# Decoder layer: segmented self-attention, cross-attention and routed expert feed-forward with layernorms

A Trainium2 kernel in raw Bass, and a series of changes to it. Each change is traced through the code, then its result is given.

The first part runs batches through a software pipeline: each iteration has six steps, and in a step the tensor engine computes scores, transposes probabilities, multiplies by the values for units of earlier steps, and runs projection jobs from `JOBS`, each with its own batch lag. The jobs alternate between the two halves of `ps_m`; `computed` tells the Activation or Vector engine that a result is ready, and `taken` tells the tensor engine that the half is free. The second part routes rows to experts and loops over `NTILE` tiles, with `xgT`, `hs`, `hT` and `ys` double-buffered and a ring of `XR` = 4 slots for gathered rows, biases and stores. In these two loops, cross-engine orders, and most same-engine ones, are explicit semaphores whose targets are computed from the batch or tile index by `Signal.at`.

## The inputs

The reference program's inputs, by name, type and shape:

~~~text
x: float32 [16, 256, 256]
ctx_1024: float32 [16, 77, 256]
L0_attn_W_qkv: float32 [256, 768]
L0_attn_W_out: float32 [256, 256]
L0_xattn_Wq: float32 [256, 256]
L0_xattn_bq: float32 [256]
L0_xattn_Wk: float32 [256, 256]
L0_xattn_bk: float32 [256]
L0_xattn_Wv: float32 [256, 256]
L0_xattn_bv: float32 [256]
L0_xattn_Wo: float32 [256, 256]
L0_xattn_bo: float32 [256]
L0_ffn_router_w: float32 [256, 14]
L0_ffn_w1: float32 [14, 256, 512]
L0_ffn_b1: float32 [14, 512]
L0_ffn_w2: float32 [14, 512, 256]
L0_ffn_b2: float32 [14, 256]
~~~

## The kernel

This version passes the check below. Parts that the changes do not touch are left out, as marked.

~~~python
from contextlib import ExitStack
import concourse.bass as bass
import numpy as np
from concourse import mybir
P = 128
F32 = mybir.dt.float32
U32 = mybir.dt.uint32
I32 = mybir.dt.int32
ALU = mybir.AluOpType
ACT = mybir.ActivationFunctionType
AX = mybir.AxisListType.X
EPS = 1e-5
class Signal:
    def __init__(self, sem, per, unit=1):
        self.sem, self.per, self.unit = sem, per, unit
    def at(self, b, k=None):
        k = self.per - 1 if k is None else k
        return (b * self.per + (k + 1)) * self.unit
def wait(eng, sig, b, k=None):
    if isinstance(b, int) and b < 0:
        return
    eng.wait_ge(sig.sem, sig.at(b, k))
def decoder_layer(nc, x, ctx_in, w_qkv, w_out, wq, bq, wk, bk, wv, bv, wo, bo, router_w, w1, b1, w2, b2, out):
    B, S, D = x.shape
    K2 = ctx_in.shape[1]
    E, _, F = w1.shape
    H = 16
    DH = D // H
    SEG = 128
    NSEG = S // SEG
    KEYS = SEG // 2
    KC = D // P
    FC = F // P
    HH = H // KC
    NT = B * S // P
    TPB = S // P
    NTILE = NT + E - 1
    SCALE = float(DH) ** -0.5
    CH = -(-HH * K2 // P)
    LASTROWS = HH * K2 - (CH - 1) * P
# ... lines 41 to 45 left out
    with ExitStack() as top:
        def alloc(stack, name, shape, dt=F32):
            return stack.enter_context(nc.sbuf_tensor(name, shape, dt))
        def psum(name, shape):
            return top.enter_context(nc.psum_tensor(name, shape, F32))
        def signal(name, per, unit=1):
            return Signal(top.enter_context(nc.semaphore(name)), per, unit)
# ... lines 53 to 59 left out
        logits = alloc(top, "logits", [P, NT, E])
        ident = alloc(top, "ident", [P, P])
        ones = alloc(top, "ones", [P, P])
        b1t = alloc(top, "b1t", [P, E * FC])
        eps = alloc(top, "eps", [P, 1])
        neg_half = alloc(top, "neg_half", [P, 1])
        with ExitStack() as part1:
            def sb1(name, shape, dt=F32):
                return alloc(part1, name, shape, dt)
            wqkv_s = sb1("wqkv_s", [P, KC, 3 * D])
            wout_s = sb1("wout_s", [P, KC, D])
            wT = sb1("wT", [P, 4, KC, D])
            router_s = sb1("router_s", [P, KC, E])
            bq_s = sb1("bq_s", [P, KC])
            bk_s = sb1("bk_s", [P, KC])
            bv_s = sb1("bv_s", [P, KC])
            bo_s = sb1("bo_s", [P, D])
            kmask = sb1("kmask", [P, HH])
            vmask = sb1("vmask", [P, CH, 64])
            xs = sb1("xs", [P, TPB, D])
            xres = sb1("xres", [P, TPB, D])
            xT = sb1("xT", [P, KC, S])
            xkT = sb1("xkT", [P, KC, NSEG, 2, KEYS])
            qT = sb1("qT", [P, KC, S])
            kT = sb1("kT", [P, KC, NSEG, KEYS])
# ... lines 85 to 115 left out
        NG = NT * E
        XR = 4
        with ExitStack() as part2:
            def sb2(name, shape, dt=F32):
                return alloc(part2, name, shape, dt)
# ... lines 121 to 166 left out
        x2_dram = nc.dram_tensor("x2_rows", (B * S, D), F32, kind="Internal").ap()
# ... lines 168 to 179 left out
        UN = {"a": 2, "x": 4}
# ... lines 181 to 193 left out
        JN = {"xT": 2, "q": 2, "k": 1, "v": 2, "oa": 2, "x1T": 2, "ctxT": 1, "kx": 1, "qx": 2, "vx": 3, "ox": 2,
# ... lines 195 to 217 left out
        table_ready = signal("table_ready", 1)
        f_names = ("idx_g_made", "idx_s_made", "xgT_done", "xgT_copied", "h_done", "h_copied", "hT_done", "gelu_done", "y_done",
                   "bias_added", "res_done", "st3_done", "mv3_done", "ve3_done", "rs3_done", "ln3_done")
        f = {n: signal(n, 1) for n in f_names}
        gathered = [signal(f"gathered{m}", 1, 16) for m in range(XR)]
        b2_loaded = [signal(f"b2_loaded{m}", 1, 16) for m in range(XR)]
        stored = [signal(f"stored{m}", 1, 16) for m in range(XR)]
        def wait_ring(eng, ring, g, m, behind=0):
            wait(eng, ring[(m - behind) % XR], g + (m - behind) // XR)
        def exists(b):
            return not isinstance(b, int) or 0 <= b < B
        JOBS = [
            [("ctxT", 0, 2), ("ox", 0, 3), ("kx", 0, 2), ("x1T", 1, 2)],
            [("qx", 0, 2), ("qx", 1, 2)],
            [("ox", 1, 3), ("vx", 0, 2), ("vx", 1, 2), ("vx", 2, 2)],
            [("oa", 0, 1), ("x2T", 0, 3), ("xT", 0, 0), ("xT", 1, 0), ("rt", 0, 3)],
            [("oa", 1, 1), ("q", 0, 0), ("q", 1, 0), ("k", 0, 0)],
            [("x2T", 1, 3), ("v", 0, 0), ("v", 1, 0), ("x1T", 0, 1), ("rt", 1, 3)],
        ]
        FLAT = [j for step in JOBS for j in step]
        assert len(FLAT) % 2 == 0
        UNITS = [("a", 0), ("a", 1), ("x", 0), ("x", 1), ("x", 2), ("x", 3)]
        LAG = {"a": 1, "x": 2}
        LAST_LAG = 3
        FIRST_FULL = LAST_LAG + 1
        def job_before(n, i):
            for back in range(2, 4 * len(FLAT), 2):
                m, it = (n - back) % len(FLAT), i + (n - back) // len(FLAT)
                if exists(it - FLAT[m][2]):
                    return FLAT[m][0], FLAT[m][1], it - FLAT[m][2]
            return None
        def unit_at(n, i):
            it = i + n // 6
            kind, k = UNITS[n % 6]
            return kind, k, it - LAG[kind], (n % 6) % 2
        def unit_before(n, i, by):
            for back in range(by, 24, by):
                u = unit_at(n - back, i)
                if exists(u[2]):
                    return u[:3]
            return None
        def wait_for(eng, signals, event):
            if event is not None:
                wait(eng, signals[event[0]], event[2], event[1])
        def bank_of(n):
            return ps_m[:, n % 2, 0:256]
        def jobs_of(step, i):
            start = sum(len(s) for s in JOBS[:step])
            for n, (job, k, lag) in enumerate(JOBS[step], start):
                if exists(i - lag):
                    yield n, job, k, i - lag
        block = top.enter_context(nc.Block())
        DVE_LEXP, DVE_ONEHOT, POOL2 = 3, 7, 4
        out_rows = out.rearrange("b s d -> (b s) d")
        def tail_of_part1(eng):
            for sig in part1_signals:
                wait(eng, sig, B - 1)
        N_LOADS = 12
        def for_tiles(eng, one, extra):
            first, last = 2 * XR, (NTILE - 2) // XR * XR
            for j in range(first):
                one(j, j // XR, j % XR)
            with eng.Fori(first // XR, last // XR) as g:
                for m in range(XR):
                    one(g * XR + m, g, m)
            for j in range(last, NTILE + extra):
                one(j, j // XR, j % XR)
# ... lines 285 to 291 left out
        def settled(eng):
            eng.sem_inc(carried.sem, 1)
        def sp_iteration(sp, i):
            p, a, c, z = i, i - 1, i - 2, i - 3
            if exists(a):
                wait(sp, taken["oa"], a - 1, 1)
                sp.dma_start(xres[:], x_tiles(a)).then_inc(xres_loaded.sem, 16)
                wait(sp, computed["ctxT"], a - 1)
                sp.dma_start(ctx_s[0:K2, :], row_of(ctx_in, a)).then_inc(ctx_loaded.sem, 16)
            if exists(z):
# ... lines 302 to 305 left out
            if not isinstance(i, int) or i < B - 1:
                wait(sp, computed["xT"], p)
                sp.dma_start(xs[:], x_tiles(p + 1)).then_inc(x_loaded.sem, 16)
        def row_of(t, b):
# ... lines 310 to 312 left out
        def x_tiles(b):
            return row_of(x, b).rearrange("(t p) d -> p t d", p=P)
# ... lines 315 to 327 left out
            sp.dma_start(d1, s1.rearrange("(c p) f -> p c f", p=P)).then_inc(experts_loaded.sem, 16)
            sp.dma_start(d2, s2.rearrange("(c p) d -> p c d", p=P)).then_inc(experts_loaded.sem, 16)
        @block.sync
        def _(sp):
            def load(dst, src):
                sp.dma_start(dst, src).then_inc(w_loaded.sem, 16)
            sp.dma_start(xs[:], x_tiles(0)).then_inc(x_loaded.sem, 16)
            load(wqkv_s[:], w_qkv.rearrange("(c p) n -> p c n", p=P))
            for n, w in enumerate((wq, wk, wv, wo)):
                raw = w_raw[n // 2][:, n % 2, 0:KC * D].rearrange("p (c d) -> p c d", c=KC)
                load(raw, w.rearrange("(c p) d -> p c d", p=P))
            load(wout_s[:], w_out.rearrange("(c p) n -> p c n", p=P))
            load(router_s[:], router_w.rearrange("(c p) n -> p c n", p=P))
            for dst, src in ((bq_s, bq), (bk_s, bk), (bv_s, bv)):
                with nc.allow_non_contiguous_dma("a bias of 256 values, by partition"):
                    load(dst[:], src.rearrange("(c p) -> p c", p=P))
            load(bo_s[:], bo.rearrange("(a d) -> a d", a=1).to_broadcast([P, D]))
            load(oTa[0:E * FC, 0, 0:P], b1.rearrange("e (c p) -> (e c) p", p=P))
            early = E - (B - 1 - FIRST_FULL)
            for i in range(FIRST_FULL):
                sp_iteration(sp, i)
                if i < early:
                    load_experts(sp, i)
            with sp.Fori(FIRST_FULL, B - 1) as i:
                sp_iteration(sp, i)
                load_experts(sp, i - (FIRST_FULL - early))
            for i in range(B - 1, B + LAST_LAG):
                sp_iteration(sp, i)
            sp.wait_ge(table_ready.sem, 2)
            def b2_load(j, g, m):
                e = sp.value_load(e_i[0:1, j:j + 1] if isinstance(j, int) else e_i[0:1, bass.ds(j, 1)],
                                  min_val=0, max_val=E - 1)
                wait(sp, f["bias_added"], j - XR)
                src = b2[bass.ds(e, 1), :].to_broadcast([P, D])
                sp.dma_start(b2r[:, m, :], src).then_inc(b2_loaded[m].sem, 16)
            for_tiles(sp, b2_load, 0)
        def transpose(dst, src):
            return nc.tensor.transpose(dst, src, ident[:])
        def pe_scores(pe, n, i):
            kind, k, b, par = unit_at(n, i)
            if not exists(b):
                return
            wait_for(pe, sub_done, unit_before(n, i, 1))
            if kind == "a":
                wait(pe, taken["q"], b)
                wait(pe, kblk_made, b)
                for h in range(KC):
                    last = nc.tensor.matmul(ps_s[:, h, :], qT[:, h, k * SEG:(k + 1) * SEG],
                                            kblk[:, h, k].rearrange("p h k -> p (h k)"), start=True, stop=True)
            else:
                wait(pe, taken["qx"], b)
                wait(pe, kxblk_made, b)
                t, h = k // 2, k % 2
                for q in range(2):
                    last = nc.tensor.matmul(ps_s[:, q, 0:4 * K2], qxT[:, h, t * P:(t + 1) * P],
                                            kxblk[:, h, 4 * q:4 * q + 4].rearrange("p h k -> p (h k)"),
                                            start=True, stop=True)
            last.then_inc(sc_done[kind].sem, 1)
        def pe_probT(pe, n, i):
            kind, k, b, par = unit_at(n, i)
            if not exists(b):
                return
            wait(pe, exp_done[kind], b, k)
            wait_for(pe, pT_copied, unit_before(n, i, 1))
            width = H * KEYS if kind == "a" else HH * K2
            for c in range(-(-width // P)):
                cols = min(P, width - c * P)
                last = transpose(ps_t[0:cols, c // 4, (c % 4) * P:(c % 4) * P + P],
                                 prob[:, par, c * P:c * P + cols])
            last.then_inc(pT_done[kind].sem, 1)
        def pe_attend(pe, n, i):
            kind, k, b, par = unit_at(n, i)
            if not exists(b):
                return
            wait_for(pe, norm_done, unit_before(n, i, 1))
            wait(pe, spread_done[kind], b, k)
            for h in range(KC if kind == "a" else 1):
                last = transpose(ps_r[:, h * P:(h + 1) * P],
                                 rden_s[:, par, h * HH:(h + 1) * HH].rearrange("p h d -> p (h d)"))
            last.then_inc(r_done[kind].sem, 1)
            wait(pe, pT_copied[kind], b, k)
            if kind == "a":
                wait(pe, taken["v"], b)
                for pair in range(H // 2):
                    g, h = pair % 4, pair // 4
                    last = nc.tensor.matmul(ps_o[32 * g:32 * g + 32, h * P:(h + 1) * P],
                                            vA[:, k, 32 * pair:32 * pair + 32],
                                            probT[:, par, pair * P:(pair + 1) * P], start=True, stop=True)
            else:
                wait(pe, taken["vx"], b)
                h = k % 2
                for part in range(2):
                    for g in range(HH // 2):
                        c = 2 * g * K2 // P + part
                        rows = LASTROWS if c == CH - 1 else P
                        off = 32 * (g - G0[c])
                        last = nc.tensor.matmul(ps_o[32 * g:32 * g + 32, 0:P], vX[0:rows, c, h, off:off + 32],
                                                probT[0:rows, par, c * P:(c + 1) * P],
                                                start=(part == 0), stop=(part == 1))
            last.then_inc(pv_done[kind].sem, 1)
        def pe_job(pe, n, job, k, b, i):
            dst = bank_of(n)
            wait_for(pe, taken, job_before(n, i))
            def project(lhs, rhs, dst=dst, width=D):
                for c in range(KC):
                    last = nc.tensor.matmul(dst[:, 0:width], lhs(c), rhs(c), start=(c == 0), stop=(c == KC - 1))
                return last
# ... lines 435 to 452 left out
            elif job == "q":
                wait(pe, taken["xT"], b)
                last = project(lambda c: wqkv_s[:, c, cols], lambda c: xT[:, c, :])
            elif job == "k":
# ... lines 457 to 459 left out
            elif job == "v":
                wait(pe, taken["xT"], b)
                last = project(lambda c: xkT[:, c, k].rearrange("p w k -> p (w k)"),
                               lambda c: wqkv_s[:, c, 2 * D:3 * D])
# ... lines 464 to 466 left out
            elif job == "qx":
                wait(pe, taken["x1T"], b)
                last = project(lambda c: wT[:, 0, c, cols], lambda c: x1T[:, c, :])
            elif job == "kx":
                wait(pe, taken["ctxT"], b)
                for h in range(KC):
                    last = project(lambda c: wT[:, 1, c, h * P:(h + 1) * P],
                                   lambda c: ctxT3[:, c].rearrange("p r k -> p (r k)")[:, 0:P], dst[:, h * P:], P)
            elif job == "vx":
                wait(pe, taken["ctxT"], b)
                for m, ch in enumerate(range(2 * k, min(2 * k + 2, CH))):
                    off = ch * P % K2
                    last = project(
                        lambda c: ctxT3[:, c].rearrange("p r k -> p (r k)")[:, off:off + P],
                        lambda c: wT[:, 2, c].rearrange("p (h j) -> p h j", h=KC)[:, :, 32 * G0[ch]:32 * G0[ch] + 64],
                        dst[:, m * P:], P)
            elif job == "ox":
                wait(pe, norm_done["x"], b, 2 * k + 1)
                last = project(lambda c: oTx[:, c, cols], lambda c: wT[:, 3, c, :])
            elif job == "rt":
                wait(pe, taken["x2T"], b, k)
                last = project(lambda c: x2T[:, c, cols], lambda c: router_s[:, c, :], dst, E)
            last.then_inc(computed[job].sem, 1)
        def pe_iteration(pe, i):
            for s in range(6):
                pe_scores(pe, s, i)
                pe_probT(pe, s - 1, i)
                pe_attend(pe, s - 2, i)
                for n, job, k, b in jobs_of(s, i):
                    pe_job(pe, n, job, k, b, i)
        @block.tensor
        def _(pe):
            pe.wait_ge(w_loaded.sem, 16 * N_LOADS)
            pe.wait_ge(consts_ready.sem, 1)
            for n in range(4):
                raw = w_raw[n // 2][:, n % 2, 0:KC * D].rearrange("p (c d) -> p c d", c=KC)
                ps = (ps_s, ps_t)[n // 2][:, n % 2, :]
                for c in range(KC):
                    for r in range(KC):
                        last = transpose(ps[:, c * D + r * P:c * D + (r + 1) * P], raw[:, r, c * P:(c + 1) * P])
            nc.tensor.transpose(ps_o[:, 0:E * FC], oTa[0:E * FC, 0, 0:P],
                                ident[0:E * FC, 0:E * FC]).then_inc(wT_ready.sem, 1)
# ... lines 509 to 518 left out
            nc.tensor.matmul(ps_s[:, 0, 0:NG], tri[:], hot, start=True, stop=True)
            nc.tensor.matmul(ps_s[:, 1, 0:NG], ones[:], hot, start=True, stop=True).then_inc(counts_done.sem, 1)
            pe.wait_ge(entry_done.sem, 1)
            for t in range(NT):
# ... lines 523 to 528 left out
            def gathered_rows(j, g, m):
                wait_ring(pe, gathered, g, m)
                wait(pe, f["xgT_copied"], j - 2)
                for c in range(KC):
                    last = transpose(ps_or[:, m % 2, c * P:(c + 1) * P], xg[:, m, c * P:(c + 1) * P])
                last.then_inc(f["xgT_done"].sem, 1)
            def expert_of(j):
                return pe.value_load(e_i[0:1, j:j + 1] if isinstance(j, int) else e_i[0:1, bass.ds(j, 1)],
                                     min_val=0, max_val=E - 1)
            def one(j, g, m):
                if not isinstance(j, int) or 1 <= j <= NTILE:
                    wait(pe, f["h_copied"], j - 1)
                    wait(pe, f["gelu_done"], j - 3)
                    for c in range(FC):
                        last = transpose(ps_t[:, (m - 1) % 2, c * P:(c + 1) * P],
                                         hs[:, (m - 1) % 2, c * P:(c + 1) * P])
                    last.then_inc(f["hT_done"].sem, 1)
                if not isinstance(j, int) or j < NTILE:
                    e = expert_of(j)
                    wait(pe, f["xgT_copied"], j)
                    wait(pe, f["h_copied"], j - 2)
                    for c in range(KC):
                        last = nc.tensor.matmul(ps_s[:, m % 2, :], xgT[:, m % 2, c * P:(c + 1) * P],
                                                w1s[:, bass.ds(e, 1), c, :].rearrange("p a f -> p (a f)"),
                                                start=(c == 0), stop=(c == KC - 1))
                    last.then_inc(f["h_done"].sem, 1)
                if not isinstance(j, int) or j + 1 < NTILE:
                    gathered_rows(j + 1, g + (m + 1) // XR, (m + 1) % XR)
# ... lines 557 to 567 left out
        def act_probT(act, n, i):
            kind, k, b, par = unit_at(n, i)
            if not exists(b):
                return
            wait(act, pT_done[kind], b, k)
            wait_for(act, pv_done, unit_before(n, i, 2))
            if kind == "a":
                last = nc.scalar.copy(probT[:, par, :], ps_t[:].rearrange("p b n -> p (b n)"))
            else:
                nc.scalar.copy(probT[:, par, 0:512], ps_t[:, 0, :])
                last = nc.scalar.copy(probT[0:LASTROWS, par, 512:640], ps_t[0:LASTROWS, 1, 0:P])
            last.then_inc(pT_copied[kind].sem, 1)
        def act_spread(act, n, i):
            kind, k, b, par = unit_at(n, i)
            if not exists(b):
                return
            heads = H if kind == "a" else HH
            wait(act, rec_done[kind], b, k)
            wait_for(act, r_done, unit_before(n, i, 2))
            nc.scalar.copy(rden_s[:, par, 0:heads],
                           rden[:, par, 0:heads, None].to_broadcast([P, heads, DH])).then_inc(
                               spread_done[kind].sem, 1)
        def act_rden(act, n, i):
            kind, k, b, par = unit_at(n, i)
            if not exists(b):
                return
            wait(act, r_done[kind], b, k)
            wait_for(act, norm_done, unit_before(n, i, 1))
            width = KC * P if kind == "a" else P
            nc.scalar.copy(r_s[:, 0:width], ps_r[:, 0:width]).then_inc(r_copied[kind].sem, 1)
        def act_exp(act, n, i):
            kind, k, b, par = unit_at(n, i)
            if not exists(b):
                return
            width = H * KEYS if kind == "a" else HH * K2
            wait(act, sub_done[kind], b, k)
            nc.scalar.activation(prob[:, par, 0:width], prob[:, par, 0:width], ACT.Exp,
                                 scale=SCALE).then_inc(exp_done[kind].sem, 1)
        def act_take(act, n, job, k, b):
            src = bank_of(n)
            wait(act, computed[job], b, k)
            pair = src.rearrange("p (c n) -> p c n", c=KC)
            cols = slice(k * P, (k + 1) * P)
            if job == "xT":
                wait(act, computed["q"], b - 1)
                wait(act, computed["v"], b - 1)
                nc.scalar.copy(xT[:, :, cols], pair)
                grid = pair.rearrange("p c (r o k e) -> p c r o k e", o=2, k=8, e=2)
                dst = xkT[:, :, k].rearrange("p c w (r o k) -> p c w r o k", o=2, k=8)
                for o in range(2):
                    for c in range(KC):
                        keys = grid[:, c, None, :, o, :, o].to_broadcast([P, 2, SEG // 32, 8])
                        last = nc.scalar.copy(dst[:, c, :, :, o, :], keys)
            elif job == "q":
                wait(act, sc_done["a"], b - 1)
                last = nc.scalar.copy(qT[:, k, :], src)
            elif job == "k":
                wait(act, kblk_made, b - 1)
                last = nc.scalar.copy(kT[:].rearrange("p c s k -> p (c s k)"), src)
            elif job == "v":
                wait(act, pv_done["a"], b - 1)
                dst = vA[:, k, :].rearrange("p (g o d) -> p g o d", o=2, d=DH)
                s4 = src.rearrange("p (g o d) -> p g o d", o=2, d=DH)
                for o in range(2):
                    rows = slice(o * KEYS, (o + 1) * KEYS)
                    last = nc.scalar.copy(dst[rows, :, o, :], s4[rows, :, o, :])
            elif job == "x1T":
                wait(act, computed["qx"], b - 1)
                last = nc.scalar.copy(x1T[:, :, cols], pair)
            elif job == "ctxT":
                wait(act, computed["kx"], b - 1)
                wait(act, computed["vx"], b - 1)
                for c in range(KC):
                    last = nc.scalar.copy(ctxT3[:, c], pair[:, c, None, 0:K2].to_broadcast([P, 3, K2]))
            elif job == "kx":
                wait(act, kxblk_made, b - 1)
                for c in range(KC):
                    last = nc.scalar.activation(kxT[:, c, :], pair[:, c, 0:K2], ACT.Identity, bias=bk_s[:, c:c + 1])
            elif job == "qx":
                wait(act, sc_done["x"], b - 1)
                last = nc.scalar.activation(qxT[:, k, :], src, ACT.Identity, bias=bq_s[:, k:k + 1])
            elif job == "x2T":
                wait(act, computed["rt"], b - 1, k)
                last = nc.scalar.copy(x2T[:, :, cols], pair)
            elif job == "rt":
                t = b * TPB + k
                dst = logits[:, t, :] if isinstance(t, int) else logits[:, bass.ds(t, 1), :].rearrange("p a e -> p (a e)")
                last = nc.scalar.copy(dst, src[:, 0:E])
            last.then_inc(taken[job].sem, 1)
        BY_DVE = ("oa", "ox", "vx")
        def act_iteration(act, i):
            for s in range(6):
                act_probT(act, s - 1, i)
                act_rden(act, s - 2, i)
                act_spread(act, s - 1, i)
                mine = [j for j in jobs_of(s, i) if j[1] not in BY_DVE]
                for j in mine[:1]:
                    act_take(act, *j)
                act_exp(act, s, i)
                for j in mine[1:]:
                    act_take(act, *j)
        @block.scalar
        def _(act):
            act.wait_ge(wT_ready.sem, 1)
            for n in range(4):
                ps = (ps_s, ps_t)[n // 2][:, n % 2, :]
                nc.scalar.copy(wT[:, n].rearrange("p c d -> p (c d)"), ps)
            nc.scalar.copy(b1t[:], ps_o[:, 0:E * FC]).then_inc(wT_drained.sem, 1)
            act.wait_ge(consts_ready.sem, 1)
            loop_batches(act, act_iteration)
            act.wait_ge(dve2.sem, DVE_LEXP)
            nc.scalar.activation(lexp[:].rearrange("p t e -> p (t e)"), tmp_a[:].rearrange("p t e -> p (t e)"),
                                 ACT.Exp).then_inc(exp2_done.sem, 1)
            act.wait_ge(table_ready.sem, 2)
            def rows_copy(j, m):
                wait(act, f["xgT_done"], j)
                wait(act, f["h_done"], j - 2)
                nc.scalar.copy(xgT[:, m % 2, :], ps_or[:, m % 2, 0:D]).then_inc(f["xgT_copied"].sem, 1)
            def one(j, g, m):
                if not isinstance(j, int) or 1 <= j <= NTILE:
                    e = act.value_load(e_i[0:1, j - 1:j] if isinstance(j, int) else e_i[0:1, bass.ds(j - 1, 1)],
                                       min_val=0, max_val=E - 1)
                    wait(act, f["hT_done"], j - 1)
                    wait(act, f["y_done"], j - 3)
                    for c in range(FC):
                        last = nc.scalar.activation(hT[:, (m - 1) % 2, c, :],
                                                    ps_t[:, (m - 1) % 2, c * P:(c + 1) * P], ACT.Gelu,
                                                    bias=b1t[:, bass.ds(e * FC + c, 1)])
                    last.then_inc(f["gelu_done"].sem, 1)
                if not isinstance(j, int) or j + 1 < NTILE:
                    rows_copy(j + 1, m + 1)
            rows_copy(0, 0)
            for_tiles(act, one, 1)
        def unit_views(kind, par):
            if kind == "a":
                return (ps_s[:].rearrange("p b (h k) -> p (b h) k", k=KEYS),
                        prob[:, par, :].rearrange("p (h k) -> p h k", k=KEYS), H, mx[:, par, :],
                        mx[:, par, :, None].to_broadcast([P, H, KEYS]))
            return (ps_s[:, :, 0:4 * K2].rearrange("p b (h k) -> p b h k", k=K2),
                    prob[:, par, 0:HH * K2].rearrange("p (b h k) -> p b h k", b=2, k=K2), HH,
                    mx[:, par, 0:HH].rearrange("p (b h) -> p b h", b=2),
                    mx[:, par, 0:HH].rearrange("p (b h) -> p b h", b=2)[:, :, :, None].to_broadcast([P, 2, 4, K2]))
        def dve_softmax(dve, n, i):
            kind, k, b, par = unit_at(n, i)
            if not exists(b):
                return
            s, p, _, m, mb = unit_views(kind, par)
            wait(dve, sc_done[kind], b, k)
            nc.vector.tensor_reduce(m, s, axis=AX, op=ALU.max).then_inc(max_done[kind].sem, 1)
            wait(dve, max_done[kind], b, k)
            wait_for(dve, pT_done, unit_before(n, i, 2))
            nc.vector.tensor_tensor(p, s, mb, ALU.subtract).then_inc(sub_done[kind].sem, 1)
        def dve_denominator(dve, n, i):
            kind, k, b, par = unit_at(n, i)
            if not exists(b):
                return
            heads, width = (H, KEYS) if kind == "a" else (HH, K2)
            wait(dve, exp_done[kind], b, k)
            nc.vector.tensor_reduce(den[:, par, 0:heads],
                                    prob[:, par, 0:heads * width].rearrange("p (h k) -> p h k", k=width),
                                    axis=AX, op=ALU.add).then_inc(sum_done[kind].sem, 1)
            wait(dve, sum_done[kind], b, k)
            wait_for(dve, spread_done, unit_before(n, i, 2))
            nc.vector.reciprocal(rden[:, par, 0:heads], den[:, par, 0:heads]).then_inc(rec_done[kind].sem, 1)
        def dve_normalise(dve, n, i):
            kind, k, b, par = unit_at(n, i)
            if not exists(b):
                return
            wait(dve, pv_done[kind], b, k)
            wait(dve, r_copied[kind], b, k)
            if kind == "a":
                wait(dve, computed["oa"], b - 1, k)
                last = nc.vector.tensor_tensor(oTa[:, :, k * SEG:(k + 1) * SEG],
                                               ps_o[:, 0:256].rearrange("p (c n) -> p c n", c=KC),
                                               r_s[:].rearrange("p (c n) -> p c n", c=KC), ALU.mult)
            else:
                t, h = k // 2, k % 2
                wait(dve, computed["ox"], b - 1, t)
                last = nc.vector.tensor_tensor(oTx[:, h, t * P:(t + 1) * P], ps_o[:, 0:P], r_s[:, 0:P], ALU.mult)
            last.then_inc(norm_done[kind].sem, 1)
        def dve_take(dve, n, job, k, b):
            src = bank_of(n)
            wait(dve, computed[job], b, k)
            if job == "vx":
                wait(dve, pv_done["x"], b - 1)
                chunks = slice(2 * k, min(2 * k + 2, CH))
                m = chunks.stop - chunks.start
                nc.vector.tensor_tensor(vX[:, chunks], src[:, 0:m * P].rearrange("p (c h j) -> p c h j", c=m, h=KC),
                                        vmask[:, chunks, None, :].to_broadcast([P, m, KC, 64]),
                                        ALU.mult).then_inc(taken[job].sem, 1)
                return
            which = 1 if job == "oa" else 2
            s = sums(which, k)
            q = 2 * (which - 1) + k
            if job == "oa":
                wait(dve, xres_loaded, b)
                add = xres[:, k, :]
            else:
                wait(dve, x1r_made, b)
                add = x1r[:, k, :]
            nc.vector.tensor_tensor(s[:], src, add, ALU.add).then_inc(taken[job].sem, 1)
            wait(dve, taken[job], b, k)
            nc.vector.bn_stats(st[:, q, :], s[:]).then_inc(stats_done[which].sem, 1)
            wait(dve, stats_done[which], b, k)
            wait(dve, eps_added[which], b - 1, k)
            settled(dve)
            nc.vector.bn_aggr(mv[:, q, :], st[:, q, :]).then_inc(mean_done[which].sem, 1)
        def sums(which, k):
            return ((sum1, sum1b), (sum2, sum2b))[which - 1][k]
        def dve_layernorm(dve, which, k, b):
            if not exists(b):
                return
            q = 2 * (which - 1) + k
            wait(dve, rstd_done[which], b, k)
            if which == 1:
                wait(dve, computed["x1T"], b - 1, 1)
                wait(dve, x1r_made, b - 1)
                dst = x1
            else:
                wait(dve, computed["x2T"], b - 1, k)
                wait(dve, x2_stored[k], b - 1)
                dst = x2s
            nc.vector.tensor_scalar(dst[:, k, :], sums(which, k)[:], mv[:, q, 0:1], rstd[:, q:q + 1],
                                    ALU.subtract, ALU.mult).then_inc(ln_done[which].sem, 1)
        def dve_iteration(dve, i):
            for s in range(6):
                dve_denominator(dve, s - 1, i)
                dve_softmax(dve, s, i)
                if s in (4, 5):
                    dve_layernorm(dve, 1, s - 4, i - 1)
                if s in (1, 3):
                    dve_layernorm(dve, 2, s // 2, i - 3)
                dve_normalise(dve, s - 2, i)
                for n, job, k, b in jobs_of(s, i):
                    if job in BY_DVE:
                        dve_take(dve, n, job, k, b)
        @block.vector
        def _(dve):
            nc.vector.memset(vA[:].rearrange("p s d -> p (s d)"), 0.0)
            nc.vector.memset(eps[:], EPS)
            nc.vector.memset(neg_half[:], -0.5).then_inc(dve2.sem, 1)
            dve.wait_ge(wT_ready.sem, 2)
            dve.wait_ge(w_loaded.sem, 16 * N_LOADS)
            nc.vector.tensor_tensor(bo_s[:], ps_m[:, 0, 0:D], bo_s[:], ALU.add).then_inc(bo_ready.sem, 1)
            dve.wait_ge(consts_ready.sem, 1)
            loop_batches(dve, dve_iteration)
            chain = [1]
            def link(ins):
                chain[0] += 1
                ins.then_inc(dve2.sem, 1)
                dve.wait_ge(dve2.sem, chain[0])
                return chain[0]
# ... lines 820 to 867 left out
            nc.vector.tensor_tensor(entry[:, :, 1, :], entry[:, :, 2, :],
                                    gate[:, :, None].to_broadcast([P, NT, NTILE]), ALU.mult).then_inc(
                                        entry_done.sem, 1)
            for t in range(NT):
                if t >= 4:
                    dve.wait_ge(hot_used.sem, t - 3)
                nc.vector.tensor_scalar(hot_r[:, t % 4, :], iota_r[:], row_f[:, t:t + 1], None,
                                        ALU.is_equal).then_inc(hot_done.sem, 1)
            dve.wait_ge(hot_used.sem, NT)
            link(nc.vector.tensor_copy(table[:].rearrange("p c j -> p (c j)"), ps_m[:, 0, 0:3 * NTILE]))
            link(nc.vector.tensor_scalar(table[:, 2, :], table[:, 2, :], -float(B * S), float(B * S),
                                         ALU.mult, ALU.add))
            nc.vector.tensor_tensor(table[:, 2, :], table[:, 2, :], table[:, 0, :], ALU.add).then_inc(
                table_ready.sem, 1)
            dve.wait_ge(table_ready.sem, 2)
            def one(j, g, m):
                if not isinstance(j, int) or 2 <= j <= NTILE + 1:
                    q, r = (m - 2) % 2, (m - 2) % XR
                    wait(dve, f["y_done"], j - 2)
                    wait_ring(dve, b2_loaded, g, m, 2)
                    nc.vector.tensor_tensor(yb[:, q, :], ps_m[:, q, 0:D], b2r[:, r, :], ALU.add).then_inc(
                        f["bias_added"].sem, 1)
                    wait(dve, f["bias_added"], j - 2)
                    gates = (table[:, 1, j - 2:j - 1] if isinstance(j, int)
                             else table[:, 1, bass.ds(j - 2, 1)])
                    nc.vector.scalar_tensor_tensor(ys[:, q, :], yb[:, q, :], gates, xg[:, r, :], ALU.mult,
                                                   ALU.add).then_inc(f["res_done"].sem, 1)
                    wait(dve, f["res_done"], j - 2)
                    nc.vector.bn_stats(st3[:, q, :], ys[:, q, :]).then_inc(f["st3_done"].sem, 1)
                    wait(dve, f["st3_done"], j - 2)
                    settled(dve)
                    nc.vector.bn_aggr(mv3[:, q, :], st3[:, q, :]).then_inc(f["mv3_done"].sem, 1)
                if not isinstance(j, int) or j < NTILE:
                    wait(dve, f["h_done"], j)
                    wait(dve, f["hT_done"], j - 2)
                    nc.vector.tensor_copy(hs[:, m % 2, :], ps_s[:, m % 2, :]).then_inc(f["h_copied"].sem, 1)
                if not isinstance(j, int) or 2 <= j <= NTILE + 1:
                    q, r = (m - 2) % 2, (m - 2) % XR
                    wait(dve, f["rs3_done"], j - 2)
                    wait_ring(dve, stored, g, m, 2 + XR)
                    nc.vector.tensor_scalar(yo[:, r, :], ys[:, q, :], mv3[:, q, 0:1], rs3[:, q:q + 1],
                                            ALU.subtract, ALU.mult).then_inc(f["ln3_done"].sem, 1)
            for_tiles(dve, one, 3)
        def pool_rstd(pool, which, k, b):
            if not exists(b):
                return
            q = 2 * (which - 1) + k
            wait(pool, mean_done[which], b, k)
            wait(pool, ln_done[which], b - 1, k)
            nc.gpsimd.tensor_tensor(ve[:, q:q + 1], mv[:, q, 1:2], eps[:], ALU.add).then_inc(eps_added[which].sem, 1)
            wait(pool, eps_added[which], b, k)
            nc.gpsimd.tensor_tensor(rstd[:, q:q + 1], ve[:, q:q + 1], neg_half[:], ALU.pow).then_inc(
                rstd_done[which].sem, 1)
        def pool_iteration(pool, i):
            p, a, c, z = i, i - 1, i - 2, i - 3
            pool_rstd(pool, 2, 0, z)
            if exists(c):
                wait(pool, taken["kx"], c)
                wait(pool, sc_done["x"], c - 1)
                for h in range(KC):
# ... lines 928 to 931 left out
            if exists(c):
                wait(pool, ln_done[1], c)
                wait(pool, taken["ox"], c - 1)
                nc.gpsimd.tensor_tensor(x1r[:], x1[:], bo_s[:, None, :].to_broadcast([P, TPB, D]),
                                        ALU.add).then_inc(x1r_made.sem, 1)
# ... lines 937 to 1004 left out
            def one(j, g, m):
                if not isinstance(j, int) or j >= 3:
                    r = (m - 3) % XR
                    wait_ring(pool, stored, g, m, 3 + XR)
                    nc.gpsimd.tensor_copy(idx_s[:, r:r + 1], column(2, j - 3)).then_inc(f["idx_s_made"].sem, 1)
                    wait(pool, f["ln3_done"], j - 3)
                    wait(pool, f["idx_s_made"], j - 3)
                    settled(pool)
                    nc.gpsimd.indirect_dma_start(out_rows, bass.IndirectOffsetOnAxis(ap=idx_s[:, r:r + 1], axis=0),
                                                 yo[:, r, :], None, bounds_check=B * S - 1,
                                                 oob_is_err=False).then_inc(stored[r].sem, 16)
                if not isinstance(j, int) or 2 <= j <= NTILE + 1:
                    q = (m - 2) % 2
                    wait(pool, f["mv3_done"], j - 2)
                    wait(pool, f["ln3_done"], j - 4)
                    nc.gpsimd.tensor_tensor(ve3[:, q:q + 1], mv3[:, q, 1:2], eps[:], ALU.add).then_inc(f["ve3_done"].sem, 1)
                    wait(pool, f["ve3_done"], j - 2)
                    nc.gpsimd.tensor_tensor(rs3[:, q:q + 1], ve3[:, q:q + 1], neg_half[:], ALU.pow).then_inc(
                        f["rs3_done"].sem, 1)
                if not isinstance(j, int) or j + 2 < NTILE:
                    gather(j + 2, g + (m + 2) // XR, (m + 2) % XR)
# ... lines 1026 to 1030 left out
_INS = ["x", "ctx_1024", "L0_attn_W_qkv", "L0_attn_W_out", "L0_xattn_Wq", "L0_xattn_bq", "L0_xattn_Wk",
        "L0_xattn_bk", "L0_xattn_Wv", "L0_xattn_bv", "L0_xattn_Wo", "L0_xattn_bo", "L0_ffn_router_w", "L0_ffn_w1",
        "L0_ffn_b1", "L0_ffn_w2", "L0_ffn_b2"]
def kernel(**inputs):
# ... lines 1035 to 1038 left out
    for name in _INS:
        a = np.ascontiguousarray(inputs[name])
        arrays[f"in_{name}"] = a
        args.append(nc.dram_tensor(f"in_{name}", a.shape, mybir.dt.from_np(a.dtype), kind="ExternalInput").ap())
    shape = inputs["x"].shape
    args.append(nc.dram_tensor("out", shape, mybir.dt.float32, kind="ExternalOutput").ap())
# ... lines 1045 to 1048 left out
~~~

## The check

Each version is built for the chip and then run in the instruction-level simulator with its race detector on. The run must end, and the outputs must be finite and agree with the reference within bounds. A version can fail by a data race (a PSUM bank conflict among them), a semaphore race, a deadlock, NaN or inf, wrong values, a read of memory that it has not written, or a refusal by the build. The simulator fills memory that was never written with NaN and refuses most reads of bytes that still belong to an earlier tile.

## Change 1, to the kernel above

~~~diff
--- before.py
+++ after.py
@@ -69,7 +69,7 @@
             wqkv_s = sb1("wqkv_s", [P, KC, 3 * D])
             wout_s = sb1("wout_s", [P, KC, D])
             wT = sb1("wT", [P, 4, KC, D])
-            router_s = sb1("router_s", [P, KC, E])
+            router_s = sb1("router_s", [P, KC, 64])
             bq_s = sb1("bq_s", [P, KC])
             bk_s = sb1("bk_s", [P, KC])
             bv_s = sb1("bv_s", [P, KC])
@@ -227,13 +227,17 @@
         def exists(b):
             return not isinstance(b, int) or 0 <= b < B
         JOBS = [
-            [("ctxT", 0, 2), ("ox", 0, 3), ("kx", 0, 2), ("x1T", 1, 2)],
-            [("qx", 0, 2), ("qx", 1, 2)],
-            [("ox", 1, 3), ("vx", 0, 2), ("vx", 1, 2), ("vx", 2, 2)],
-            [("oa", 0, 1), ("x2T", 0, 3), ("xT", 0, 0), ("xT", 1, 0), ("rt", 0, 3)],
-            [("oa", 1, 1), ("q", 0, 0), ("q", 1, 0), ("k", 0, 0)],
-            [("x2T", 1, 3), ("v", 0, 0), ("v", 1, 0), ("x1T", 0, 1), ("rt", 1, 3)],
+            [("ctxT", 0, 2), ("ox", 0, 3), ("x1T", 1, 2), ("kx", 0, 2)],
+            [("qx", 0, 2), ("qx", 1, 2), ("x2T", 0, 3)],
+            [("vx", 0, 2), ("ox", 1, 3), ("vx", 1, 2), ("vx", 2, 2)],
+            [("xT", 0, 0), ("oa", 0, 1), ("xT", 1, 0), ("rt", 0, 3)],
+            [("q", 0, 0), ("oa", 1, 1), ("k", 0, 0), ("q", 1, 0)],
+            [("v", 0, 0), ("x2T", 1, 3), ("v", 1, 0), ("x1T", 0, 1), ("rt", 1, 3)],
         ]
+        PE_ORDER = ("scores", "job", "probT", "job", "attend")
+        ACT_ORDER = ("job", "probT", "spread", "rden", "exp")
+        DVE_ORDER = ("softmax", "denominator", "layernorm", "normalise")
+        LN_STEPS = {4: (1, 0), 5: (1, 1), 1: (2, 0), 3: (2, 1)}
         FLAT = [j for step in JOBS for j in step]
         assert len(FLAT) % 2 == 0
         UNITS = [("a", 0), ("a", 1), ("x", 0), ("x", 1), ("x", 2), ("x", 3)]
@@ -337,7 +341,7 @@
                 raw = w_raw[n // 2][:, n % 2, 0:KC * D].rearrange("p (c d) -> p c d", c=KC)
                 load(raw, w.rearrange("(c p) d -> p c d", p=P))
             load(wout_s[:], w_out.rearrange("(c p) n -> p c n", p=P))
-            load(router_s[:], router_w.rearrange("(c p) n -> p c n", p=P))
+            load(router_s[:, :, 0:E], router_w.rearrange("(c p) n -> p c n", p=P))
             for dst, src in ((bq_s, bq), (bk_s, bk), (bv_s, bv)):
                 with nc.allow_non_contiguous_dma("a bias of 256 values, by partition"):
                     load(dst[:], src.rearrange("(c p) -> p c", p=P))
@@ -485,15 +489,22 @@
                 last = project(lambda c: oTx[:, c, cols], lambda c: wT[:, 3, c, :])
             elif job == "rt":
                 wait(pe, taken["x2T"], b, k)
-                last = project(lambda c: x2T[:, c, cols], lambda c: router_s[:, c, :], dst, E)
+                last = project(lambda c: x2T[:, c, cols], lambda c: router_s[:, c, :], dst, 64)
             last.then_inc(computed[job].sem, 1)
         def pe_iteration(pe, i):
             for s in range(6):
-                pe_scores(pe, s, i)
-                pe_probT(pe, s - 1, i)
-                pe_attend(pe, s - 2, i)
-                for n, job, k, b in jobs_of(s, i):
-                    pe_job(pe, n, job, k, b, i)
+                jobs = list(jobs_of(s, i))
+                for what in PE_ORDER:
+                    if what == "scores":
+                        pe_scores(pe, s, i)
+                    elif what == "probT":
+                        pe_probT(pe, s - 1, i)
+                    elif what == "attend":
+                        pe_attend(pe, s - 2, i)
+                    elif what == "job" and jobs:
+                        pe_job(pe, *jobs.pop(0), i)
+                for job in jobs:
+                    pe_job(pe, *job, i)
         @block.tensor
         def _(pe):
             pe.wait_ge(w_loaded.sem, 16 * N_LOADS)
@@ -657,15 +668,20 @@
         BY_DVE = ("oa", "ox", "vx")
         def act_iteration(act, i):
             for s in range(6):
-                act_probT(act, s - 1, i)
-                act_rden(act, s - 2, i)
-                act_spread(act, s - 1, i)
                 mine = [j for j in jobs_of(s, i) if j[1] not in BY_DVE]
-                for j in mine[:1]:
-                    act_take(act, *j)
-                act_exp(act, s, i)
-                for j in mine[1:]:
-                    act_take(act, *j)
+                for what in ACT_ORDER:
+                    if what == "probT":
+                        act_probT(act, s - 1, i)
+                    elif what == "rden":
+                        act_rden(act, s - 2, i)
+                    elif what == "spread":
+                        act_spread(act, s - 1, i)
+                    elif what == "exp":
+                        act_exp(act, s, i)
+                    elif what == "job" and mine:
+                        act_take(act, *mine.pop(0))
+                for job in mine:
+                    act_take(act, *job)
         @block.scalar
         def _(act):
             act.wait_ge(wT_ready.sem, 1)
@@ -791,19 +807,25 @@
                                     ALU.subtract, ALU.mult).then_inc(ln_done[which].sem, 1)
         def dve_iteration(dve, i):
             for s in range(6):
-                dve_denominator(dve, s - 1, i)
-                dve_softmax(dve, s, i)
-                if s in (4, 5):
-                    dve_layernorm(dve, 1, s - 4, i - 1)
-                if s in (1, 3):
-                    dve_layernorm(dve, 2, s // 2, i - 3)
-                dve_normalise(dve, s - 2, i)
-                for n, job, k, b in jobs_of(s, i):
-                    if job in BY_DVE:
-                        dve_take(dve, n, job, k, b)
+                mine = [j for j in jobs_of(s, i) if j[1] in BY_DVE]
+                for what in DVE_ORDER:
+                    if what == "denominator":
+                        dve_denominator(dve, s - 1, i)
+                    elif what == "softmax":
+                        dve_softmax(dve, s, i)
+                    elif what == "layernorm" and s in LN_STEPS:
+                        which, k = LN_STEPS[s]
+                        dve_layernorm(dve, which, k, i - (1 if which == 1 else 3))
+                    elif what == "normalise":
+                        dve_normalise(dve, s - 2, i)
+                    elif what == "job" and mine:
+                        dve_take(dve, *mine.pop(0))
+                for job in mine:
+                    dve_take(dve, *job)
         @block.vector
         def _(dve):
             nc.vector.memset(vA[:].rearrange("p s d -> p (s d)"), 0.0)
+            nc.vector.memset(router_s[:, :, E:], 0.0)
             nc.vector.memset(eps[:], EPS)
             nc.vector.memset(neg_half[:], -0.5).then_inc(dve2.sem, 1)
             dve.wait_ge(wT_ready.sem, 2)
~~~

The change pads `router_s` to 64 columns with a zeroing memset, reorders `JOBS`, and fills the job slots of three engines by popping from the jobs that exist. Two things are to be checked: whether every `taken` that `pe_job` awaits in the ramp iterations can arrive without a later `pe_attend`, and whether the memset of `router_s` is ordered before the "rt" matmul reads it.

In iteration 2, lag 2 gives "vx" its batch 0, while `("ox", 1, 3)` would be batch -1 and is not yielded. `jobs_of` therefore returns only "vx" 0, 1 and 2 for step 2. `jobs.pop(0)` puts "vx" 0 into the first slot of `PE_ORDER` and "vx" 1, index 9, into the second, ahead of `pe_attend` for unit 0.

`job_before(9, 2)` is index 7, so "vx" 1 waits for `taken["vx"]` to reach 1. The Vector engine adds that in `dve_take`, and since `DVE_ORDER` has no "job", its takes follow `dve_normalise`. In step 2 that call handles unit `("a", 0)` of batch 1 and waits for `pv_done["a"]` to reach 1 * 2 + 1 = 3. Batch 0 supplied 2. The third comes from the `pe_attend` queued behind "vx" 1, so each engine waits for the other.

The memset precedes, on the Vector engine's FIFO queue, every subtract that raises `sub_done`, which `pe_scores` awaits from iteration 1. "rt" first exists in iteration 3, so that place holds, and the pipeline deadlocks before it.

Verdict: it deadlocks.

Result: the version deadlocked.

~~~text
DeadlockException: Deadlock detected!
simulate(): machine quiescent with 5 timeline(s) still parked — deadlock:
  Core 0: PE waits for DVE, DVE waits for PE.
  The program has branches, so an instruction said to be still to come may never run.
  Core 0: PE is stuck at I-691 (EventSemaphore, just before kernel.py:437): taken_vx (Sem161) is 0 and must be >= 1. DVE I-4822 (TensorTensor, kernel.py:771) would add 1, but comes 2 instructions after I-4819, where DVE is stuck; 14 more instructions would add to it.
  Core 0: DVE is stuck at I-4819 (EventSemaphore, just before kernel.py:756): pv_done_a (Sem121) is 2 and must be >= 3. PE I-709 (Matmult, kernel.py:417) would add 1, but comes 16 instructions after I-691, where PE is stuck; 7 more instructions would add to it.
[cut]
~~~

## Change 2, to the kernel above

~~~diff
--- before.py
+++ after.py
@@ -679,11 +679,12 @@
             nc.scalar.activation(lexp[:].rearrange("p t e -> p (t e)"), tmp_a[:].rearrange("p t e -> p (t e)"),
                                  ACT.Exp).then_inc(exp2_done.sem, 1)
             act.wait_ge(table_ready.sem, 2)
-            def rows_copy(j, m):
-                wait(act, f["xgT_done"], j)
-                wait(act, f["h_done"], j - 2)
-                nc.scalar.copy(xgT[:, m % 2, :], ps_or[:, m % 2, 0:D]).then_inc(f["xgT_copied"].sem, 1)
             def one(j, g, m):
+                if not isinstance(j, int) or j < NTILE:
+                    wait(act, f["xgT_done"], j)
+                    wait(act, f["h_done"], j - 2)
+                    nc.scalar.copy(xgT[:, m % 2, :], ps_or[:, m % 2, 0:D]).then_inc(
+                        f["xgT_copied"].sem, 1)
                 if not isinstance(j, int) or 1 <= j <= NTILE:
                     e = act.value_load(e_i[0:1, j - 1:j] if isinstance(j, int) else e_i[0:1, bass.ds(j - 1, 1)],
                                        min_val=0, max_val=E - 1)
@@ -694,9 +695,6 @@
                                                     ps_t[:, (m - 1) % 2, c * P:(c + 1) * P], ACT.Gelu,
                                                     bias=b1t[:, bass.ds(e * FC + c, 1)])
                     last.then_inc(f["gelu_done"].sem, 1)
-                if not isinstance(j, int) or j + 1 < NTILE:
-                    rows_copy(j + 1, m + 1)
-            rows_copy(0, 0)
             for_tiles(act, one, 1)
         def unit_views(kind, par):
             if kind == "a":
~~~

The change drops `rows_copy` and its call for tile 0, and places the `xgT` copy of tile `j` at the head of the Activation engine's `one`. Two things are to be checked: whether the `xgT_copied` and `gelu_done` steps come in an order that the tensor engine's waits can meet, and whether each tile gets exactly one copy into its own half of `xgT`.

On the Activation engine `one(j)` now issues the copy of tile j, then the gelu of tile j - 1: copy 0, copy 1, gelu 0, copy 2, gelu 1. The removed code, copy 0 first and then gelu j - 1 and copy j + 1 per call, issues that same sequence. Copy j waits for `xgT_done` of j, which from j = 1 on the tensor engine's call for j - 1 raises through `gathered_rows`, and for `h_done` of j - 2. Both stand before the matmul that awaits `xgT_copied` of j. The tensor engine's transposes of tile j - 1 want `gelu_done` of j - 3, which the Activation engine issues in `one(j - 2)`. No wait points forward.

`for_tiles(act, one, 1)` runs j from 0 to `NTILE`, and the guard `j < NTILE` gives one copy to each of `NTILE` tiles. The symbolic trips end below `last`, at most `NTILE` - 2, so none overshoots. `XR` is 4, so `m % 2` equals j % 2. The half's previous reader is the matmul of tile j - 2, finished once `h_done` of j - 2 is reached. Both places hold.

Verdict: it passes the check.

Result: the version passed the check.

## Change 3, to the kernel above

~~~diff
--- before.py
+++ after.py
@@ -69,7 +69,7 @@
             wqkv_s = sb1("wqkv_s", [P, KC, 3 * D])
             wout_s = sb1("wout_s", [P, KC, D])
             wT = sb1("wT", [P, 4, KC, D])
-            router_s = sb1("router_s", [P, KC, E])
+            router_s = sb1("router_s", [P, KC, 64])
             bq_s = sb1("bq_s", [P, KC])
             bk_s = sb1("bk_s", [P, KC])
             bv_s = sb1("bv_s", [P, KC])
@@ -337,7 +337,7 @@
                 raw = w_raw[n // 2][:, n % 2, 0:KC * D].rearrange("p (c d) -> p c d", c=KC)
                 load(raw, w.rearrange("(c p) d -> p c d", p=P))
             load(wout_s[:], w_out.rearrange("(c p) n -> p c n", p=P))
-            load(router_s[:], router_w.rearrange("(c p) n -> p c n", p=P))
+            load(router_s[:, :, 0:E], router_w.rearrange("(c p) n -> p c n", p=P))
             for dst, src in ((bq_s, bq), (bk_s, bk), (bv_s, bv)):
                 with nc.allow_non_contiguous_dma("a bias of 256 values, by partition"):
                     load(dst[:], src.rearrange("(c p) -> p c", p=P))
@@ -485,7 +485,7 @@
                 last = project(lambda c: oTx[:, c, cols], lambda c: wT[:, 3, c, :])
             elif job == "rt":
                 wait(pe, taken["x2T"], b, k)
-                last = project(lambda c: x2T[:, c, cols], lambda c: router_s[:, c, :], dst, E)
+                last = project(lambda c: x2T[:, c, cols], lambda c: router_s[:, c, :], dst, 64)
             last.then_inc(computed[job].sem, 1)
         def pe_iteration(pe, i):
             for s in range(6):
@@ -804,6 +804,7 @@
         @block.vector
         def _(dve):
             nc.vector.memset(vA[:].rearrange("p s d -> p (s d)"), 0.0)
+            nc.vector.memset(router_s[:, :, E:], 0.0)
             nc.vector.memset(eps[:], EPS)
             nc.vector.memset(neg_half[:], -0.5).then_inc(dve2.sem, 1)
             dve.wait_ge(wT_ready.sem, 2)
~~~

The change widens `router_s` to 64 columns, loads the weights into the first `E`, zeroes the others with a Vector memset, and lets the "rt" matmul read all 64. Two things are to be checked: whether the memset of `router_s` is ordered before the "rt" matmul by a chain of semaphores, and whether the memset and the load together write every column without overlapping.

`nc.vector.memset(router_s[:, :, E:], 0.0)` stands near the head of the Vector block, before any wait. The subtracts in `dve_softmax` come later on that queue and raise `sub_done`; the Trainium skill's PSUM page calls the VectorE queue strict FIFO. On the tensor engine `pe_scores` for unit `("a", 1)` of batch 0 runs in iteration 1 and waits, through `unit_before`, for `sub_done["a"]` to reach 1. "rt" has lag 3, so its first matmul comes in iteration 3, behind that wait. The chain memset, subtract, `sub_done`, "rt" is complete.

The load fills columns 0 to E - 1 and the memset E to 63, in both `KC` rows, which makes 64 columns with no shared byte. The DMA and the memset need no order between them. `pe.wait_ge(w_loaded.sem, 16 * N_LOADS)` puts the load before every matmul. The product is 64 wide and fits the 256 columns of `bank_of(n)`, and `act_take` copies `src[:, 0:E]`, so `logits` receives the true columns alone. Every byte read has been written.

Verdict: it passes the check.

Result: the version passed the check.

## Change 4, on top of change 3

~~~diff
--- before.py
+++ after.py
@@ -227,13 +227,17 @@
         def exists(b):
             return not isinstance(b, int) or 0 <= b < B
         JOBS = [
-            [("ctxT", 0, 2), ("ox", 0, 3), ("kx", 0, 2), ("x1T", 1, 2)],
-            [("qx", 0, 2), ("qx", 1, 2)],
-            [("ox", 1, 3), ("vx", 0, 2), ("vx", 1, 2), ("vx", 2, 2)],
-            [("oa", 0, 1), ("x2T", 0, 3), ("xT", 0, 0), ("xT", 1, 0), ("rt", 0, 3)],
-            [("oa", 1, 1), ("q", 0, 0), ("q", 1, 0), ("k", 0, 0)],
-            [("x2T", 1, 3), ("v", 0, 0), ("v", 1, 0), ("x1T", 0, 1), ("rt", 1, 3)],
+            [("ctxT", 0, 2), ("ox", 0, 3), ("x1T", 1, 2), ("kx", 0, 2)],
+            [("qx", 0, 2), ("qx", 1, 2), ("x2T", 0, 3)],
+            [("vx", 0, 2), ("ox", 1, 3), ("vx", 1, 2), ("vx", 2, 2)],
+            [("xT", 0, 0), ("oa", 0, 1), ("xT", 1, 0), ("rt", 0, 3)],
+            [("q", 0, 0), ("oa", 1, 1), ("k", 0, 0), ("q", 1, 0)],
+            [("v", 0, 0), ("x2T", 1, 3), ("v", 1, 0), ("x1T", 0, 1), ("rt", 1, 3)],
         ]
+        PE_ORDER = ("scores", "job", "probT", "job", "attend")
+        ACT_ORDER = ("job", "probT", "spread", "rden", "exp")
+        DVE_ORDER = ("softmax", "denominator", "layernorm", "normalise")
+        LN_STEPS = {4: (1, 0), 5: (1, 1), 1: (2, 0), 3: (2, 1)}
         FLAT = [j for step in JOBS for j in step]
         assert len(FLAT) % 2 == 0
         UNITS = [("a", 0), ("a", 1), ("x", 0), ("x", 1), ("x", 2), ("x", 3)]
@@ -261,11 +265,17 @@
                 wait(eng, signals[event[0]], event[2], event[1])
         def bank_of(n):
             return ps_m[:, n % 2, 0:256]
-        def jobs_of(step, i):
+        def step_of(order, step, i, mine=lambda job: True):
             start = sum(len(s) for s in JOBS[:step])
-            for n, (job, k, lag) in enumerate(JOBS[step], start):
-                if exists(i - lag):
-                    yield n, job, k, i - lag
+            jobs = [(n, job, k, lag) for n, (job, k, lag) in enumerate(JOBS[step], start) if mine(job)]
+            places = list(order) + ["job"] * (len(jobs) - order.count("job"))
+            for what in places:
+                if what != "job":
+                    yield what, None
+                elif jobs:
+                    n, job, k, lag = jobs.pop(0)
+                    if exists(i - lag):
+                        yield what, (n, job, k, i - lag)
         block = top.enter_context(nc.Block())
         DVE_LEXP, DVE_ONEHOT, POOL2 = 3, 7, 4
         out_rows = out.rearrange("b s d -> (b s) d")
@@ -489,11 +499,15 @@
             last.then_inc(computed[job].sem, 1)
         def pe_iteration(pe, i):
             for s in range(6):
-                pe_scores(pe, s, i)
-                pe_probT(pe, s - 1, i)
-                pe_attend(pe, s - 2, i)
-                for n, job, k, b in jobs_of(s, i):
-                    pe_job(pe, n, job, k, b, i)
+                for what, job in step_of(PE_ORDER, s, i):
+                    if what == "scores":
+                        pe_scores(pe, s, i)
+                    elif what == "probT":
+                        pe_probT(pe, s - 1, i)
+                    elif what == "attend":
+                        pe_attend(pe, s - 2, i)
+                    else:
+                        pe_job(pe, *job, i)
         @block.tensor
         def _(pe):
             pe.wait_ge(w_loaded.sem, 16 * N_LOADS)
@@ -657,15 +671,17 @@
         BY_DVE = ("oa", "ox", "vx")
         def act_iteration(act, i):
             for s in range(6):
-                act_probT(act, s - 1, i)
-                act_rden(act, s - 2, i)
-                act_spread(act, s - 1, i)
-                mine = [j for j in jobs_of(s, i) if j[1] not in BY_DVE]
-                for j in mine[:1]:
-                    act_take(act, *j)
-                act_exp(act, s, i)
-                for j in mine[1:]:
-                    act_take(act, *j)
+                for what, job in step_of(ACT_ORDER, s, i, lambda j: j not in BY_DVE):
+                    if what == "probT":
+                        act_probT(act, s - 1, i)
+                    elif what == "rden":
+                        act_rden(act, s - 2, i)
+                    elif what == "spread":
+                        act_spread(act, s - 1, i)
+                    elif what == "exp":
+                        act_exp(act, s, i)
+                    else:
+                        act_take(act, *job)
         @block.scalar
         def _(act):
             act.wait_ge(wT_ready.sem, 1)
@@ -791,16 +807,19 @@
                                     ALU.subtract, ALU.mult).then_inc(ln_done[which].sem, 1)
         def dve_iteration(dve, i):
             for s in range(6):
-                dve_denominator(dve, s - 1, i)
-                dve_softmax(dve, s, i)
-                if s in (4, 5):
-                    dve_layernorm(dve, 1, s - 4, i - 1)
-                if s in (1, 3):
-                    dve_layernorm(dve, 2, s // 2, i - 3)
-                dve_normalise(dve, s - 2, i)
-                for n, job, k, b in jobs_of(s, i):
-                    if job in BY_DVE:
-                        dve_take(dve, n, job, k, b)
+                for what, job in step_of(DVE_ORDER, s, i, lambda j: j in BY_DVE):
+                    if what == "denominator":
+                        dve_denominator(dve, s - 1, i)
+                    elif what == "softmax":
+                        dve_softmax(dve, s, i)
+                    elif what == "layernorm":
+                        which, k = LN_STEPS.get(s, (0, 0))
+                        if which:
+                            dve_layernorm(dve, which, k, i - (1 if which == 1 else 3))
+                    elif what == "normalise":
+                        dve_normalise(dve, s - 2, i)
+                    else:
+                        dve_take(dve, *job)
         @block.vector
         def _(dve):
             nc.vector.memset(vA[:].rearrange("p s d -> p (s d)"), 0.0)
~~~

The change reorders `JOBS` and makes three engines follow order tuples through `step_of`, where a job that does not exist still uses up its slot. Two things are to be checked: whether each `taken` that `pe_job` awaits can arrive without a later `pe_attend` in any iteration, and whether "x2T" 0 in its new step finds its `ln_done` reachable and its bank free.

`step_of` builds its places from all of a step's jobs and pops one per slot before it tests `exists`. So only the first two entries of a step can stand before `pe_attend`. If the step's first index is n0, these are n0 and n0 + 1, and `job_before` looks back by 2 or more, to an earlier step. If that job is the Vector engine's, it is taken after `dve_normalise` of its own step, whose `pv_done` comes from an attend already issued; the Activation engine's waits in that earlier step likewise reach no later attend. Jobs from the third on follow the attend; in iteration 2 the missing "ox" 1 leaves its slot empty, and "vx" 1 waits for "vx" 0 only after unit 0 is attended.

"x2T" 0 is index 6, third in step 1. `LN_STEPS` runs its layernorm in the Vector engine's step 1, ahead of `dve_normalise`. That needs `rstd_done[2]` from the head of `pool_iteration`, fed by `mean_done[2]` of "ox" 0 in step 0; its other waits name batch b - 1. Its bank was last used by index 4, "qx" 0, which the Activation engine takes first in step 1. When "qx" has no batch left, the search goes further back. No circle forms.

Verdict: it passes the check.

Result: the version passed the check.

## Change 5, on top of change 4

~~~diff
--- before.py
+++ after.py
@@ -235,7 +235,7 @@
             [("v", 0, 0), ("x2T", 1, 3), ("v", 1, 0), ("x1T", 0, 1), ("rt", 1, 3)],
         ]
         PE_ORDER = ("scores", "job", "probT", "job", "attend")
-        ACT_ORDER = ("job", "probT", "spread", "rden", "exp")
+        ACT_ORDER = ("job", "probT", "spread", "rden", "job", "exp")
         DVE_ORDER = ("softmax", "denominator", "layernorm", "normalise")
         LN_STEPS = {4: (1, 0), 5: (1, 1), 1: (2, 0), 3: (2, 1)}
         FLAT = [j for step in JOBS for j in step]
~~~

The change adds a second job slot to `ACT_ORDER`, so that in each step the Activation engine takes its second job before `act_exp`. Two things are to be checked: whether the `computed` that this second job awaits can arrive without the same step's `act_exp`, and whether the buffers it writes, such as `xT`, `x1T` and `kT`, are still guarded against their earlier readers.

The Activation engine's second jobs are "x1T" 1, "qx" 1, none in step 2, "xT" 1, "k" and "x2T" 1. On the tensor engine each is the second or third job of the same step. Besides earlier jobs, what precedes it there is at most `pe_scores` of unit s, awaiting `sub_done` of s - 1; `pe_probT` of s - 1, awaiting `exp_done` of s - 1; and `pe_attend` of s - 2. The bank waits name the step's first job, already taken, or an earlier step. `exp_done` of unit s is awaited only one step later, by `pe_probT` and `dve_denominator`, so taking the job before `act_exp` closes no circle.

Each of these copies in `act_take` stays behind its own guard, which names batch b - 1. "xT" waits for `computed["q"]` and `computed["v"]`; matmuls complete in program order and "k" stands before the last "q", so all projections are covered. "x1T" waits for `computed["qx"]`. "k" waits for `kblk_made` of b - 1, which `pe_scores` already needed in step 0 of that iteration. "x2T" waits for `computed["rt"]`, "qx" for `sc_done["x"]`. No buffer is rewritten under a reader.

Verdict: it passes the check.

Result: the version passed the check.
